# A change to a kernel

A Trainium2 kernel in Tile. Each change is traced through the code before it is run; then its result is given, and at the end why.

## The inputs

From the reference program:

~~~python
kernel_name = 'mk_adj_ffn_d2_adj_256_b86f90'
~~~

The reference program's inputs, by name, type and shape:

~~~text
x: float32 [128, 64, 256]
adj: float32 [128, 64, 64]
L0_gnn_gamma: float32 [256]
L0_gnn_beta: float32 [256]
L0_gnn_W_self: float32 [256, 256]
L0_gnn_W_neigh: float32 [256, 256]
L0_ffn_W1: float32 [256, 1024]
L0_ffn_b1: float32 [1024]
L0_ffn_Wg: float32 [1024, 8]
L0_ffn_bg: float32 [8]
L0_ffn_Wd: float32 [8, 1024, 256]
L0_ffn_bd: float32 [8, 256]
L1_gnn_W: float32 [256, 256]
L1_gnn_a: float32 [512, 1]
L1_gnn_gamma: float32 [256]
L1_gnn_beta: float32 [256]
L1_ffn_W_gat: float32 [256, 16]
L1_ffn_att_src: float32 [4, 4]
L1_ffn_att_dst: float32 [4, 4]
L1_ffn_b_gat: float32 [16]
L1_ffn_ln_gamma: float32 [16]
L1_ffn_ln_beta: float32 [16]
L1_ffn_W1: float32 [4, 256, 512]
L1_ffn_b1: float32 [4, 512]
L1_ffn_W2: float32 [4, 512, 256]
L1_ffn_b2: float32 [4, 256]
L1_ffn_edge_index: int32 [2, 1048576]
~~~

## The kernel

This version passes the check below. Parts that the changes do not touch are left out, as marked.

~~~python
# ... lines 1 to 5 stand in the diff
from concourse.masks import make_identity
from concourse._compat import with_exitstack
F32 = mybir.dt.float32
I32 = mybir.dt.int32
U32 = mybir.dt.uint32
U8 = mybir.dt.uint8
BF16 = mybir.dt.bfloat16
AF = mybir.ActivationFunctionType
ALU = mybir.AluOpType
AX = mybir.AxisListType
PSUM = bass.MemoryType.PSUM
DRAM = bass.MemoryType.DRAM
P = 128
NT = 64
N = P * NT
D = 256
GR = 4
PART = 2
FIRST, SECOND, COMBINE, TABLES = 2 * PART, 2 * PART + 1, 3 * PART + 1, 4 * PART + 2
RING = COMBINE - SECOND + 1
NG = NT // GR
NSLOT = 72
SURE = 68
EPS = 1e-5
NEG = -9000000000000000.0
HALVES = (slice(0, 64), slice(64, 128))
HEADS = 4
NEXP = 4
HC = HEADS * NEXP
CH = HEADS + HC
SUB = 2
NSUB = 64
PER = SUB * NSUB
# ... lines 39 to 48 left out
NB = 16
HB = NT // NB
ET = 9
LIST = NB * ET
PL = 24
NPC = 3
RK = 8
BEHIND = 4
PARTS = 2
ROUTED = 4 * PARTS
DENSE = NG - ROUTED
RT = ROUTED // PARTS * GR
PAIRS = RT + 3
# ... lines 62 to 96 left out
):
    nc = tc.nc
    V, S = nc.vector, nc.scalar
    FD = f0_w1.shape[1]
    NH = FD // P
    E0 = f0_wg.shape[1]
# ... lines 103 to 108 left out
    def row(ap):
# ... lines 110 to 114 left out
    const = ctx.enter_context(tc.tile_pool(name="const", bufs=1, reuse_waits="tile"))
# ... lines 116 to 122 left out
    def root_of_bits(dst, v, guess, work):
        V.tensor_scalar(work.bitcast(I32), v.bitcast(I32), 1, None, ALU.logical_shift_right)
        V.tensor_scalar(guess.bitcast(I32), work.bitcast(I32), -1.0, float(0x5F3759DF), ALU.mult, ALU.add)
        for j in range(3):
            V.tensor_tensor(work, guess, v, ALU.mult)
            V.scalar_tensor_tensor(work, work, -0.5, guess, ALU.mult, ALU.mult)
            V.scalar_tensor_tensor(dst if j == 2 else guess, work, 1.5, guess, ALU.add, ALU.mult)
    def moments(raw, sm, df, var):
        V.tensor_tensor(sm, raw[:, :, :, 1], raw[:, :, :, 4], ALU.add)
        V.tensor_tensor(df, raw[:, :, :, 1], raw[:, :, :, 4], ALU.subtract)
        V.tensor_tensor(var, raw[:, :, :, 2], raw[:, :, :, 5], ALU.add)
        V.scalar_tensor_tensor(df, df, 0.25, df, ALU.mult, ALU.mult)
        V.scalar_tensor_tensor(var, var, 1.0 / D, df, ALU.mult, ALU.add)
# ... lines 136 to 148 left out
    dram = ctx.enter_context(tc.tile_pool(name="dram", bufs=1, space=DRAM))
    left = dram.tile([n_left, P, PER], F32, name="left")
    hrows = dram.tile([E0 * N, FD], F32, name="hrows")
    yrows = dram.tile([NSLOT * P, D], F32, name="yrows")
    psel = const.tile([P, NT], F32, name="psel")
    row_y = const.tile([P, NT], I32, name="row_y")
# ... lines 155 to 159 left out
    def pairs_equal(pool, numbers, of, k, n, name):
        o = pool.tile([P, k // 2, n, 2], BF16, name=name)
        shape = [P, k // 2, n, 2]
        V.tensor_tensor(
            o,
            numbers.unsqueeze(1).to_broadcast(shape),
            of.rearrange("p (j e) -> p j e", e=2).unsqueeze(2).to_broadcast(shape),
            ALU.is_equal,
# ... lines 168 to 173 stand in the diff
            self.iota = []
            for n, name in ((P, "iota_l"), (NT, "iota_h")):
                wi = pool.tile([P, n, 2], BF16, name=name)
                nc.gpsimd.iota(
                    wi, pattern=[[1, n], [0, 2]], base=0, channel_multiplier=0, allow_small_or_imprecise_dtypes=True
                )
                self.iota.append(wi)
            self.before = pool.tile([P, P], BF16, name="before")
            nc.gpsimd.memset(self.before, 1.0)
            nc.gpsimd.affine_select(
                self.before,
                self.before,
                pattern=[[1, P]],
                compare_op=ALU.is_gt,
                fill=0.0,
                base=0,
                channel_multiplier=-1,
            )
            self.nth = pool.tile([P, PL], F32, name="nth")
# ... lines 193 to 270 left out
        def finish(self, pool):
            work = pool.tile([P, n_extra * PER + 2 * NB * PL], F32, name="work")
# ... lines 273 to 351 left out
            V.tensor_copy(sorted_keys["row"], some)
# ... lines 353 to 362 left out
            V.tensor_scalar(ri, bits, 21, 128, ALU.logical_shift_right, ALU.bitwise_and)
            V.tensor_tensor(some, some, ri, ALU.bitwise_or)
            V.tensor_copy(sorted_keys["pieces"][:, :, :, 2], some)
    late = ctx.enter_context(ExitStack())
    with tc.tile_pool(name="w0", bufs=1, reuse_waits="tile") as w0, tc.tile_pool(name="kp", bufs=1, reuse_waits="tile") as kp:
        w1 = w0.tile([P, 2, FD], F32, name="w1")
        b1 = w0.tile([P, NH], F32, name="b1")
        nc.scalar.dma_start(b1, f0_b1.rearrange("(q p) -> p q", p=P))
        wg = w0.tile([P, NH, 32], F32, name="wg")
        nc.gpsimd.memset(wg, 0.0)
        nc.scalar.dma_start(wg[:, :, 0:E0], f0_wg.rearrange("(q p) e -> p q e", p=P))
        bg = w0.tile([P, 1], F32, name="bg")
        nc.gpsimd.memset(bg, 0.0)
        nc.scalar.dma_start(bg[0:E0, :], f0_bg.rearrange("(e o) -> e o", o=1))
        sel = w0.tile([P, E0], F32, name="sel")
        V.tensor_reduce(sel, ident.rearrange("p (j e) -> p e j", j=4)[:, 0:E0, :], AX.X, ALU.add)
# ... lines 379 to 384 stand in the diff
            V.memset(order[:, e : e + 1], float(E0 - e))
        pos = w0.tile([P, NT], I32, name="pos")
        with tc.tile_pool(name="bg1", bufs=1, reuse_waits="tile") as bg1, tc.tile_pool(
            name="psg0", bufs=1, space=PSUM, reuse_waits="tile"
        ) as psg0:
            keys = Keys(kp)
            def hidden(zT, hTs):
                for q in range(NH):
                    hT = bh.tile([P, GR * P], F32, name="hT")
                    hTs.append(hT)
# ... lines 395 to 399 left out
                    gelus.append(S.activation(hT, ph, AF.Gelu, bias=b1[:, q : q + 1]).ins)
                    yield
            gelus = []
            with tc.tile_pool(name="b2", bufs=1, reuse_waits="tile") as b2, tc.tile_pool(
                name="bh", bufs=NH + 2, reuse_waits="tile"
            ) as bh, tc.tile_pool(name="bg2", bufs=2, reuse_waits="tile") as bg2, tc.tile_pool(
                name="psb", bufs=2, space=PSUM
            ) as psb, tc.tile_pool(name="psa", bufs=3, space=PSUM) as psa, tc.tile_pool(
                name="kc", bufs=1, reuse_waits="tile"
            ) as keys.work:
# ... lines 410 to 457 left out
                M = PART * GR
                fac = bg1.tile([P, n_parts + 2, 4, M], F32, name="fac")
                shift = bg1.tile([P, n_parts + 2, 2, M], F32, name="shift")
                found = {}
                def next_found(i):
                    found[i] = bg2.tile([P, 2, M, 6], F32, name="raw"), bg2.tile([P, 2, M], F32, name="deg")
                    V.memset(found[i][0], 1.0)
                    V.memset(found[i][1], 1.0)
                def look(part, i):
                    raw, deg = found[i]
# ... lines 468 to 484 left out
                def make(i):
                    raw, deg = found.pop(i)
                    sm, df, var = (bg2.tile([P, 2, M], F32, name=n) for n in ("sm", "df", "var"))
                    ve, guess, work = (bg2.tile([P, 4, M], F32, name=n) for n in ("ve", "guess", "work"))
# ... lines 489 to 496 left out
                    last = V.scalar_tensor_tensor(to[:, 2:4, :], deg, 0.0, to[:, 2:4, :], ALU.not_equal, ALU.mult)
                    first_made.append(last.ins)
                first_made = []
                def graph(g):
# ... lines 501 to 504 left out
                    for k in range(GR):
                        S.activation(
# ... lines 507 to 510 left out
                            scale=f[:, 1, m + k : m + k + 1],
# ... lines 512 to 565 left out
                    S.activation(sp, sp, AF.Exp, scale=-1.0)
# ... lines 567 to 569 left out
                    raw = found[i + 1][0]
                    for k in range(GR):
                        V.bn_stats(raw[:, 0, m + k, :], x[:, GR * g + k, :])
                    yield
                before = keys.before
                ones = bg1.tile([P, P], BF16, name="ones")
                nc.gpsimd.memset(ones, 1.0)
                base = bg1.tile([P, E0], F32, name="base")
                for e in range(E0):
                    V.memset(base[:, e : e + 1], float(e * N))
                iota_s = bg1.tile([P, NSLOT], F32, name="iota_s")
# ... lines 581 to 586 stand in the diff
                V.memset(run[:, 0, 0, :], 0.0)
                sends = []
                def alone(send):
                    for other in sends:
                        tc.declare_no_dep(send.ins, other, reason="no two write the same row")
                    sends.append(send.ins)
                def gated(g):
                    i, m = g // PART + 2, g % PART * GR
                    zT = b2.tile([P, 2, GR * P], F32, name="zT")
                    zs = []
                    with tc.issue_after(gelus[-3]) if gelus else ExitStack():
                        for k in range(GR):
                            z = b2.tile([P, D], F32, name=f"z{k}")
                            S.activation(
# ... lines 601 to 604 left out
                                scale=fac[:, i, 0, m + k : m + k + 1],
# ... lines 606 to 616 left out
                    def turned(q):
# ... lines 618 to 631 left out
                    l4 = bh.tile([P, GR * P], F32, name="hT")
# ... lines 633 to 645 left out
                    sm = bg2.tile([P, GR], F32, name="psum")
# ... lines 647 to 663 left out
                    pk = psg0.tile([P, GR * P], F32, name="ms")[:, 0 : GR * E0]
# ... lines 665 to 677 left out
                    for k in range(GR):
                        t = GR * g + k
                        alone(
                            nc.gpsimd.indirect_dma_start(
                                hrows, bass.IndirectOffsetOnAxis(ap=pos[:, t : t + 1], axis=0), rows[:, k, :], None
# ... lines 683 to 685 left out
                def chain(*of):
                    for v in of:
                        yield from v
                next_found(-1)
                for _ in look(0, -1):
                    pass
                make(-1)
                next_found(0)
# ... lines 694 to 699 stand in the diff
                        yield
                        make(i)
                        yield
                        if i + 2 < n_parts:
                            yield from look(i + 2, i + 1)
                    streams = []
                    if i < n_parts + 1:
                        streams.append((factors(), 6))
                    gs = range(PART * i, PART * i + PART)
                    if i < n_parts:
                        streams.append((chain(*map(graph, gs)), 15 * PART))
                    if i >= 2:
                        streams.append((chain(*(gated(g - 2 * PART) for g in gs)), 17 * PART))
                    if i == 1:
                        with tc.issue_after(first_made[-1]):
                            for e in range(E0):
                                nc.sync.dma_start(
# ... lines 717 to 722 stand in the diff
                    mix(streams)
                    if i == n_parts - 1:
                        for e in range(E0):
                            nc.sync.dma_start(wd[:, e], f0_wd[e].rearrange("(q p) f -> p q f", p=P))
            with tc.tile_pool(name="bg3", bufs=1, reuse_waits="tile") as bg3:
                pk = psg0.tile([P, GR * P], F32, name="ms")
                nc.tensor.matmul(pk[:, 0:E0], ones, run[:, NG, 0, :], start=True, stop=True)
                full = bg3.tile([P, E0], I32, name="full")
                V.tensor_scalar(full, pk[:, 0:E0], float(P - 1), None, ALU.add)
                V.tensor_scalar(full, full, 7, None, ALU.logical_shift_right)
                tiles = bg3.tile([P, E0], F32, name="tiles")
                V.tensor_copy(tiles, full)
                end = bg3.tile([P, E0], F32, name="end")
# ... lines 736 to 784 stand in the diff
                shift = bg3.tile([P, E0], F32, name="shift_y")
                V.tensor_scalar(shift, tiles, float(P), -float(N), ALU.mult, ALU.add)
                V.tensor_tensor(shift, shift, up, ALU.subtract)
                V.tensor_copy(row_y, posf)
                for e in range(E0):
                    V.tensor_scalar(move, posf, at[:, e : e + 1], up[:, e : e + 1], ALU.is_ge, ALU.mult)
                    last = V.tensor_tensor(row_y, row_y, move, ALU.add).ins
                    if e < E0 - 1:
                        V.tensor_scalar(move, posf, float((e + 1) * N), shift[:, e : e + 1], ALU.is_ge, ALU.mult)
                        last = V.tensor_tensor(row_y, row_y, move, ALU.add).ins
        keep = ctx.enter_context(tc.tile_pool(name="keep", bufs=1, side="right", reuse_waits="tile"))
        sorted_keys["pieces"] = keep.tile([P, NB, PL, NPC], BF16, name="pieces")
        for name in ("row", "tile"):
            sorted_keys[name] = keep.tile([P, NB, PL], BF16, name=f"key_{name}")
# ... lines 799 to 806 stand in the diff
                    return of_keys.enter_context(tc.tile_pool(name=name, bufs=bufs, reuse_waits="tile", **more))
                bm, keys.work, keys.twice = pool("bm", 1), pool("kw", 1), pool("kt", 2)
                keys.psum, psl = pool("psp", 1, space=PSUM), pool("psl", 1, space=PSUM)
# ... lines 810 to 815 stand in the diff
                        if t % GR == 0:
                            ssl = slice(t, t + GR)
                            _, at = nc.values_load_multi_w_load_instructions(
                                slot_row[0:1, ssl],
                                engines=(mybir.EngineType.SP,),
                                min_val=0,
                                max_val=E0 * N - P,
                                skip_runtime_bounds_check_because=why,
                            )
                            _, ex = nc.values_load_multi_w_load_instructions(
                                slot_e[0:1, ssl],
                                engines=(mybir.EngineType.SP, mybir.EngineType.PE),
                                min_val=0,
# ... lines 829 to 836 stand in the diff
                        h = loaded.pop(t)
                        hT = turned[t] = bt.tile([P, NH, P], F32, name="hTt")
                        for i in range(0, NH, GR):
# ... lines 840 to 844 left out
                            S.copy(hT[:, i : i + GR, :].rearrange("p q n -> p (q n)"), th)
                    for t in range(first, min(first + 2, end)):
                        load(t)
                    turn(first)
                    for t in range(first, end):
                        if t + 2 < end:
# ... lines 851 to 857 stand in the diff
                        for q in range(NH):
                            nc.tensor.matmul(
                                py,
                                hT[:, q, :],
                                wd[:, bass.ds(e, 1), q, :].rearrange("p e f -> p (e f)"),
                                start=(q == 0),
                                stop=(q == NH - 1),
# ... lines 865 to 871 stand in the diff
                w2r = c0.tile([P, 2, 64], F32, name="w2r")
                wgat = c0.tile([P, 2, 32], F32, name="wgat")
                V.memset(wgat, 0.0)
                def weights():
                    nc.sync.dma_start(wx[:, :, 1 : D + 1], g1_w.rearrange("(c p) f -> p c f", p=P))
                    nc.sync.dma_start(wgat[:, :, HEADS:CH], f1_wgat.rearrange("(c p) f -> p c f", p=P))
                    v = c0.tile([P, 2], F32, name="v")
                    for i in range(2):
                        a = bs.tile([P, D], F32, name="bd")
                        nc.sync.dma_start(a, g1_a.rearrange("(i f) o -> i (f o)", i=2)[i : i + 1].to_broadcast([P, D]))
                        yield
                        for c in range(2):
                            pd = bs.tile([P, D], F32, name="y")
                            V.tensor_tensor(pd, wx[:, c, 1 : D + 1], a, ALU.mult)
                            V.tensor_reduce(v[:, c : c + 1] if i else wx[:, c, 0:1], pd, AX.X, ALU.add)
                    V.tensor_copy(w2r, v.unsqueeze(2).to_broadcast([P, 2, 64]))
                    for a, at in ((f1_asrc, 0), (f1_adst, CH)):
                        att = bs.tile([P, D], F32, name="bd")[:, 0:HC]
                        nc.sync.dma_start(att, row(a.rearrange("h c -> (h c)")).to_broadcast([P, HC]))
                        yield
                        pd = bs.tile([P, D], F32, name="y")[:, 0 : 2 * HC].rearrange("p (w c) -> p w c", w=2)
                        V.tensor_tensor(pd, wgat[:, :, HEADS:CH], att.unsqueeze(1).to_broadcast([P, 2, HC]), ALU.mult)
                        V.tensor_reduce(
# ... lines 895 to 909 stand in the diff
                with tc.If(n_more > 0, preferred_fallthrough_block=False):
                    for _ in slots(SURE, NSLOT):
                        pass
    wp = ctx.enter_context(tc.tile_pool(name="w1p", bufs=1, reuse_waits="tile"))
# ... lines 914 to 920 left out
    def load_weights():
# ... lines 922 to 924 left out
        nc.sync.dma_start(b1, f1_b1.rearrange("e (q p) -> p e q", p=P))
        for t, of in ((b2, f1_b2.rearrange("e f -> (e f)")), (bgat, f1_bgat), (lng, f1_lng), (lnb, f1_lnb)):
            nc.sync.dma_start(t, row(of).to_broadcast(t.shape))
# ... lines 928 to 934 stand in the diff
    tdst = dram.tile([N, 2 * HEADS], F32, name="tdst")
    tsrc_t = tsrc.rearrange("(t p) c -> p t c", p=P)
    def factors(g, norm, k):
        s = g + (0, SECOND, COMBINE)[norm]
        i = s % PART * GR + k
        return [facs[s // PART][:, f, norm, i : i + 1] for f in range(3)]
    def scaled(dst, src, g, norm, k):
        scale, shift, mean = factors(g, norm, k)
        if norm == 0:
            S.activation(dst, src, AF.Identity, bias=shift, scale=scale)
        else:
            V.tensor_scalar(dst, src, mean, scale, ALU.subtract, ALU.mult)
# ... lines 947 to 955 left out
    to = {}
# ... lines 957 to 961 left out
    def experts(g, take):
        zT = zTs.pop(g)
        for e in range(NEXP):
            hTs = []
            for q in range(NH1):
# ... lines 967 to 971 left out
                hT = to["hT"]()
# ... lines 973 to 1008 left out
    with ExitStack() as of_c:
        def pool(name, bufs, **more):
            return of_c.enter_context(tc.tile_pool(name=name, bufs=bufs, reuse_waits="tile", **more))
        c1, c2, cf, cz, by = pool("c1", 1), pool("c2", 2), pool("cf", 3), pool("cz", 6), pool("by", GR + 2)
# ... lines 1013 to 1017 left out
        for i in range(2):
            b = c1.tile([P, GR, P], F32, name=f"pb{i}")
            V.memset(b, 0.0)
            pbs.append(b)
            wh = c1.tile([P, GR, D + 2], F32, name=f"wh{i}")
# ... lines 1023 to 1029 stand in the diff
            ys = []
            for k in range(GR):
                t = GR * g + k
                y = by.tile([P, D], F32, name="yin")
                nc.gpsimd.indirect_dma_start(
                    y, None, yrows, bass.IndirectOffsetOnAxis(ap=row_y[:, t : t + 1], axis=0)
                )
                ys.append(y)
            if PART <= g <= FIRST:
                ahead = made["factors"]
            elif FIRST < g <= 2 * FIRST:
                ahead = made["scores"]
# ... lines 1042 to 1063 left out
        def first(g):
# ... lines 1065 to 1124 left out
        def combine(g):
            hp = ring[:, g % RING]
            hn = cz.tile([P, GR, D], F32, name="z")
            for k in range(GR):
                scale, _, mean = factors(g, 1, k)
# ... lines 1130 to 1141 left out
        def tables(g):
# ... lines 1143 to 1146 left out
            hT = psc.tile([P, D + 1], F32, name="ph")[:, 0:P]
            for c in range(2):
                for k in range(GR):
                    nc.tensor.matmul(
                        hT[32 * k : 32 * k + 32, :],
# ... lines 1152 to 1156 left out
            h4 = c2.tile([P, P], F32, name="h4")
            S.copy(h4, hT)
# ... lines 1159 to 1162 left out
            rows = hps[:, 0 : 32 * GR].rearrange("p (k c) -> p k c", c=32)
            tsl = slice(GR * g, GR * g + GR)
            V.tensor_copy(ts[:, tsl, :], rows[:, :, 0:CH])
            V.tensor_copy(td[:, tsl, 0:HEADS], rows[:, :, CH : CH + HEADS])
# ... lines 1167 to 1183 stand in the diff
                "zT": lambda: zp1.tile([P, 2, GR * P], F32, name="zT"),
                "hT": lambda: hc.tile([P, GR * P], F32, name="hT"),
                "ph": lambda: psc.tile([P, GR * P], F32, name="p2"),
                "py": lambda: psc.tile([P, D + 1], F32, name="pw")[:, 0:D],
                "y": lambda: by.tile([P, D], F32, name="yin"),
# ... lines 1189 to 1195 stand in the diff
                V.memset(made["raw"], 0.0)
                V.memset(made["eps"], EPS)
            streams = []
            for of, by_steps in ((back, 0), (combine, COMBINE), (tables, TABLES), (second, SECOND), (first, FIRST)):
                if 0 <= s - by_steps < NG:
                    streams.append((of(s - by_steps), 2 if of == second and s % 2 else 0))
            if s == TABLES + 1:
                with tc.issue_after(made["sent"]):
                    load_weights()
            r = 0
            while streams:
                streams = [(st, at) for st, at in streams if at > r or next(st, s) is None]
# ... lines 1208 to 1221 left out
    e1 = ctx.enter_context(tc.tile_pool(name="e1", bufs=1, reuse_waits="tile"))
    acc = e1.tile([P, CH, NT], F32, name="acc")
    iota = e1.tile([P, P], F32, name="iota")
# ... lines 1225 to 1231 left out
    def prologue(tz, pool):
# ... lines 1233 to 1247 left out
        up = pool.tile([P, NT, HEADS], F32, name="up")
# ... lines 1249 to 1255 left out
        last = pool.tile([P, CH], F32, name="last")
# ... lines 1257 to 1259 left out
        nc.gpsimd.iota(iota_i, pattern=[[1, P]], base=0, channel_multiplier=0)
        V.tensor_copy(iota, iota_i)
        nc.gpsimd.iota(
            own_p, pattern=[[0, 1]], base=0, channel_multiplier=1, allow_small_or_imprecise_dtypes=True
# ... lines 1264 to 1326 left out
    def sort(b, pool, psum):
        at = pool.tile([P, PL, ET], BF16, name="at")
# ... lines 1329 to 1342 left out
        pk = psum.tile([P, NPC * ET], F32, name="ps")
# ... lines 1344 to 1354 left out
        found = pool.tile([P, NPC, ET], F32, name="found")
# ... lines 1356 to 1376 left out
    def edges_of_lists(pool, psum, td3):
        behind = 3
        fss, fds, made, rows = {}, {}, {}, {}
# ... lines 1380 to 1389 left out
                got = ahead.tile([P, CH], F32, name="got")
# ... lines 1391 to 1395 left out
                    to = pool.tile([P, ET, P], BF16, name="to")
# ... lines 1397 to 1442 left out
    ahead = ctx.enter_context(tc.tile_pool(name="ahead", bufs=5, reuse_waits="tile"))
    zp2 = ctx.enter_context(tc.tile_pool(name="zp2", bufs=1, reuse_waits="tile"))
    hp = ctx.enter_context(tc.tile_pool(name="hp", bufs=8, reuse_waits="tile"))
    yp = ctx.enter_context(tc.tile_pool(name="yp", bufs=6, reuse_waits="tile"))
# ... lines 1447 to 1452 left out
            "hT": lambda: hp.tile([P, GR * P], F32, name="hT"),
            "ph": lambda: psum.tile([P, GR * P], F32, name="ph"),
            "py": lambda: psy.tile([P, D], F32, name="py"),
            "y": lambda: yp.tile([P, D], F32, name="y"),
        }
    with tc.tile_pool(name="pp", bufs=1, reuse_waits="tile") as pp, tc.tile_pool(name="pse", bufs=4, space=PSUM, reuse_waits="tile") as pse, tc.tile_pool(
        name="psy", bufs=2, space=PSUM
    ) as psy, tc.tile_pool(name="psm", bufs=1, space=PSUM, reuse_waits="tile") as psm:
# ... lines 1461 to 1472 left out
        none = e1.tile([P, D], F32, name="none")
        nc.gpsimd.memset(none, 0.0)
        for of in (prologue(to["tz"], pp), sort(lists[0], pp, psm), sort(lists[1], pp, psm)):
            for _ in of:
                next(units)
    with tc.tile_pool(name="ei", bufs=2, reuse_waits="tile") as eip, tc.tile_pool(name="em", bufs=1, reuse_waits="tile") as emp, tc.tile_pool(
# ... lines 1479 to 1532 left out
    gp = ctx.enter_context(tc.tile_pool(name="gp", bufs=1, reuse_waits="tile"))
    psf = ctx.enter_context(tc.tile_pool(name="psf", bufs=4, space=PSUM))
    psy = ctx.enter_context(tc.tile_pool(name="psy", bufs=2, space=PSUM))
# ... lines 1536 to 1575 left out
        rs, guess, work = (of(name) for name in ("rs", "guess", "work"))
# ... lines 1577 to 1599 left out
        to = gate[:, :, t0:t1]
# ... lines 1601 to 1624 left out
        row = pool.tile([P, NEXP, RT], F32, name="row")
# ... lines 1626 to 1632 left out
        end = pool.tile([P, NEXP + 1], F32, name="end")
# ... lines 1634 to 1638 left out
        first = pool.tile([P, NEXP], F32, name="first")
# ... lines 1640 to 1645 left out
            at = pool.tile([P, RT], F32, name="at")
# ... lines 1647 to 1654 left out
        past = pool.tile([P, PAIRS, NEXP], F32, name="past")
# ... lines 1656 to 1661 left out
        ex = pool.tile([P, PAIRS], F32, name="ex")
# ... lines 1663 to 1686 left out
    sz = ctx.enter_context(tc.tile_pool(name="sz", bufs=2, reuse_waits="tile"))
    sending = send(0, sz)
    with tc.tile_pool(name="ga", bufs=1, reuse_waits="tile") as ga, tc.tile_pool(
        name="em", bufs=2, reuse_waits="tile"
    ) as emp, tc.tile_pool(name="psm", bufs=1, space=PSUM, reuse_waits="tile") as psm:
        before = ga.tile([P, P], BF16, name="before")
        ones = ga.tile([P, P], BF16, name="ones")
# ... lines 1694 to 1698 left out
        for v, pattern, row, base, op in (
            (before, [[1, P]], -1, 0, ALU.is_gt),
            (of_tile, [[RT, NEXP], [1, RT]], -1, 0, ALU.is_gt),
            (of_tile, [[-RT, NEXP], [0, RT]], 1, 0, ALU.is_ge),
            (of_all, [[-RT, NEXP]], 1, 0, ALU.is_ge),
            (of_all, [[RT, NEXP]], -1, RT, ALU.is_gt),
# ... lines 1705 to 1708 left out
        iota_s = ga.tile([P, PAIRS], F32, name="iota_s")
# ... lines 1710 to 1723 left out
        steps = routes()
        zeros = ((h, i) for h in range(PARTS) for i in range(PAIRS))
        for taken, _ in enumerate(edges_of_lists(emp, psm, td3)):
# ... lines 1727 to 1739 left out
        for _ in steps:
# ... lines 1741 to 1762 left out
    with tc.tile_pool(name="gd", bufs=1, reuse_waits="tile") as gd:
        steps = gates(gd, 0, T0, {})
        for _ in sending:
# ... lines 1766 to 1768 left out
        for _ in steps:
# ... lines 1770 to 1773 left out
    f2 = ctx.enter_context(tc.tile_pool(name="f2", bufs=2, reuse_waits="tile"))
    fb = ctx.enter_context(tc.tile_pool(name="fb", bufs=2, reuse_waits="tile"))
    fa = ctx.enter_context(tc.tile_pool(name="fa", bufs=7, reuse_waits="tile"))
# ... lines 1777 to 1808 left out
        of = [(h, i) for h in range(PARTS) for i in range(PAIRS)]
# ... lines 1810 to 1847 left out
        got, ys = {}, {}
# ... lines 1849 to 1866 left out
    stored = kept()
    with tc.tile_pool(name="fp", bufs=3, reuse_waits="tile") as fp:
# ... lines 1869 to 1874 left out
    for _ in moves[1]:
        pass
    steps = back(PARTS - 1)
    for n, _ in enumerate(units):
# ... lines 1879 to 1881 left out
    for of in (stored, steps):
        for _ in of:
# ... lines 1884 to 1913 left out
_OUTS = [((128, 64, 256), "float32")]
def kernel(**inputs):
# ... lines 1916 to 1922 left out
    for name in _INS:
        a = _np.ascontiguousarray(inputs[name])
        arrays[f"in_{name}_dram"] = a
        args.append(nc.dram_tensor(f"in_{name}_dram", a.shape, _mybir.dt.from_np(a.dtype), kind="ExternalInput").ap())
    for i, (shape, dtype) in enumerate(_OUTS):
        dt = _mybir.dt.from_np(_np.dtype(dtype))
        args.append(nc.dram_tensor(f"out_{i}_dram", shape, dt, kind="ExternalOutput").ap())
# ... lines 1930 to 1932 left out
    got = tuple(r.results[0][f"out_{i}_dram"] for i in range(len(_OUTS)))
    return got[0]
~~~

## The check

Each version is built for the chip and then run in the instruction-level simulator with its race detector on. The run must end, and the outputs must be finite and agree with the reference within bounds. A version can fail by a data race, a semaphore race, a deadlock, NaN or inf, wrong values, a read of memory that it has not written, or a refusal by the build. The simulator fills memory that was never written with NaN and refuses most reads of bytes that still belong to an earlier tile. Tile gives a tile its slot at its first write; tiles of one tag take their slots in the order in which the code first writes them, while other ready work may be reordered; a deadlock over slots is found when the kernel is built. The race detector takes semaphore waits and drains, with what follows from them, as order. Queue order serves between TensorE's matmuls and transposes, except in the row-tile case below; on another engine it does not order a compute instruction's write after an earlier compute instruction's read, whatever the distance. It also counts as data races, when nothing orders them, two engines on one PSUM bank and 32-partition quadrant, reads included; two matmuls from different row tiles of one tiling mode into one bank and quadrant; and two Pool instructions in which different Q7 cores both read or both write the same 16 partitions, the cores being counted from each operand's start partition. A wait on an engine's compute instruction covers its earlier compute instructions. Most reads of SBUF or PSUM bytes last written under another tensor's name are refused, padding included.

## Change 1, to the kernel above

~~~diff
--- before.py
+++ after.py
@@ -1,5 +1,6 @@
 import struct
 from contextlib import ExitStack
+from itertools import islice
 import concourse.bass as bass
 import concourse.tile as tile
 from concourse import mybir
@@ -168,6 +169,19 @@
         )
         return o
     sorted_keys = {}
+    facs = {}
+    def factors_of(raw, eps, work, fac):
+        sm, df, ve, y, w = work
+        moments(raw, sm, df, ve)
+        if eps is None:
+            V.tensor_scalar(ve, ve, EPS, None, ALU.add)
+        else:
+            V.tensor_tensor(ve, ve, eps, ALU.add)
+        scale = fac[:, 0]
+        root_of_bits(scale, ve, y, w)
+        last = V.scalar_tensor_tensor(fac[:, 1], sm, -0.5, scale, ALU.mult, ALU.mult)
+        V.tensor_scalar(fac[:, 2], sm, 0.5, None, ALU.mult)
+        return last.ins
     class Keys:
         def __init__(self, pool):
             self.slots = pool.tile([P, n_slots], F32, name="slots")
@@ -379,6 +393,7 @@
         wd = w0.tile([P, E0, NH, D], F32, name="wd")
         slot_e = w0.tile([P, NSLOT], I32, name="slot_e")
         slot_row = w0.tile([P, NSLOT], I32, name="slot_row")
+        slot_y = wg.rearrange("p q e -> p (q e)")[:, 0:NSLOT].bitcast(I32)
         more_slots = w0.tile([P, 1], I32, name="more_slots")
         order = w0.tile([P, E0], F32, name="order")
         for e in range(E0):
@@ -581,6 +596,13 @@
                 nc.gpsimd.iota(
                     iota_s, pattern=[[1, NSLOT]], base=0, channel_multiplier=0, allow_small_or_imprecise_dtypes=True
                 )
+                of_row = bg1.tile([P, 1], I32, name="of_row")
+                nc.gpsimd.iota(of_row, pattern=[[0, 1]], base=0, channel_multiplier=1)
+                V.tensor_scalar(of_row, of_row, E0 - 1, None, ALU.bitwise_and)
+                e_of_row = bg1.tile([P, 1], F32, name="e_of_row")
+                V.tensor_copy(e_of_row, of_row)
+                own_e = bg1.tile([P, E0], F32, name="own_e")
+                V.tensor_scalar(own_e, iota_s[:, 0:E0], e_of_row, None, ALU.is_equal)
                 none = bg1.tile([P, P], F32, name="none")
                 nc.gpsimd.memset(none, 0.0)
                 run = bg1.tile([P, NG + 1, GR, E0], BF16, name="run")
@@ -694,6 +716,7 @@
                 for _ in look(1, 0):
                     pass
                 chunks = iter(range(n_chunks))
+                zeros = iter(range(0, NSLOT * P, 8 * P))
                 for i in range(n_parts + 2):
                     next_found(i + 1)
                     def factors():
@@ -717,6 +740,13 @@
                                     hrows[e * N : e * N + P, :].rearrange("p (k f) -> p k f", f=P),
                                     none.unsqueeze(1).to_broadcast([P, FD // P, P]),
                                 )
+                    if i >= 2:
+                        with tc.issue_after(gelus[-1]) if gelus else ExitStack():
+                            for at in islice(zeros, 2):
+                                nc.sync.dma_start(
+                                    yrows[at : at + 8 * P, :].rearrange("(p r) (k f) -> p (r k) f", r=8, f=P),
+                                    none.unsqueeze(1).to_broadcast([P, 8 * D // P, P]),
+                                )
                     cs = [next(chunks) for _ in range((0, 1, 1, 2, 1, 2, 1, 2, 3, 3)[i])]
                     if cs:
                         streams.append((chain(*map(keys.collect, cs)), 8 * len(cs)))
@@ -736,49 +766,72 @@
                 V.tensor_copy(end[:, 0:1], tiles[:, 0:1])
                 for e in range(1, E0):
                     V.tensor_tensor(end[:, e : e + 1], end[:, e - 1 : e], tiles[:, e : e + 1], ALU.add)
-                final = bg3.tile([P, E0 + 1], F32, name="final")
-                V.memset(final[:, E0:], 0.0)
-                V.tensor_scalar(final[:, 0:E0], pk[:, 0:E0], float(-P), 0.0, ALU.add, ALU.max)
-                V.tensor_tensor(final[:, 0:E0], final[:, 0:E0], base, ALU.add)
-                steps = bg3.tile([P, E0], F32, name="steps")
-                V.tensor_tensor(steps, final[:, 1:], final[:, 0:E0], ALU.subtract)
-                most = bg3.tile([P, 1], F32, name="most")
-                V.tensor_scalar(most, end[:, E0 - 1 : E0], -1.0, None, ALU.add)
-                V.tensor_scalar(iota_s, iota_s, most, None, ALU.min)
-                past = bg3.tile([P, NSLOT, E0], BF16, name="past")
+                cols = run.rearrange("p g k e -> p (g k e)")
+                for i in range(2):
+                    for j in range(4):
+                        at = j * P + i * E0
+                        nc.tensor.matmul(
+                            pk[:, 8 + 4 * i + j : 9 + 4 * i + j], cols[:, at : at + P], ones[:, 0:1], start=True, stop=True
+                        )
+                full2 = bg3.tile([P, 8], I32, name="full2")
+                V.tensor_scalar(full2, pk[:, 8:16], float(P - 1), None, ALU.add)
+                V.tensor_scalar(full2, full2, 7, None, ALU.logical_shift_right)
+                begun = bg3.tile([P, 2, 4], F32, name="begun")
+                V.tensor_copy(begun.rearrange("p i j -> p (i j)"), full2)
+                new = bg3.tile([P, 4], BF16, name="new")
+                V.tensor_tensor(new, begun[:, 1, :], begun[:, 0, :], ALU.subtract)
+                sofar = bg3.tile([P, 4], BF16, name="sofar")
+                V.memset(sofar[:, 0:1], 0.0)
+                for j in range(1, 4):
+                    V.tensor_tensor(sofar[:, j : j + 1], sofar[:, j - 1 : j], new[:, j - 1 : j], ALU.add)
+                nc.tensor.matmul(pk[:, 16:20], before, new, start=True, stop=False)
+                nc.tensor.matmul(pk[:, 16:20], ones, sofar, start=False, stop=True)
+                final = bg3.tile([P, 2, E0], F32, name="final")
+                V.tensor_scalar(final[:, 0, :], pk[:, 0:E0], float(-P), 0.0, ALU.add, ALU.max)
+                V.tensor_tensor(final[:, 1, :], end, tiles, ALU.subtract)
+                by_e = bg3.tile([P, 2, E0], F32, name="by_e")
+                V.tensor_tensor(by_e, final, own_e.unsqueeze(1).to_broadcast([P, 2, E0]), ALU.mult)
+                bounds = bg3.tile([P, 2], F32, name="bounds")
+                V.tensor_reduce(bounds, by_e, AX.X, ALU.add)
+                V.tensor_tensor(final[:, 0, :], final[:, 0, :], base, ALU.add)
+                vals = bg3.tile([P, 4, 4], BF16, name="vals")
+                V.tensor_copy(vals[:, 0, :], e_of_row.to_broadcast([P, 4]))
+                V.tensor_copy(vals[:, 1, :], begun[:, 0, :])
+                less = bg3.tile([P, 4], F32, name="less")
+                V.tensor_scalar(less, begun[:, 0, :], float(-P), bounds[:, 0:1], ALU.mult, ALU.add)
+                V.tensor_scalar(vals[:, 2, :], less, 0.0, None, ALU.min)
+                V.tensor_scalar(vals[:, 3, :], begun[:, 0, :], bounds[:, 1:2], None, ALU.add)
+                nth = bg3.tile([P, 4], F32, name="nth_slot")
+                V.tensor_scalar(nth, new, -1.0, 1000.0, ALU.add, ALU.mult)
+                V.tensor_tensor(nth, pk[:, 16:20], nth, ALU.subtract)
+                hot = bg3.tile([P, 4, NSLOT], BF16, name="hot")
                 V.tensor_tensor(
-                    past,
-                    iota_s.unsqueeze(2).to_broadcast([P, NSLOT, E0]),
-                    end.unsqueeze(1).to_broadcast([P, NSLOT, E0]),
-                    ALU.is_ge,
+                    hot,
+                    iota_s.unsqueeze(1).to_broadcast([P, 4, NSLOT]),
+                    nth.unsqueeze(2).to_broadcast([P, 4, NSLOT]),
+                    ALU.is_equal,
                 )
-                es = bg3.tile([P, NSLOT], F32, name="es")
-                V.tensor_reduce(es, past, AX.X, ALU.add)
-                V.tensor_copy(slot_e, es)
-                most_row = bg3.tile([P, NSLOT], F32, name="most_row")
-                by_e = bg3.tile([P, NSLOT, E0], F32, name="by_e")
-                for to, of in ((iota_s, tiles), (most_row, steps)):
-                    V.tensor_tensor(by_e, past, of.unsqueeze(1).to_broadcast([P, NSLOT, E0]), ALU.mult)
-                    first = bg3.tile([P, NSLOT], F32, name="first")
-                    V.tensor_reduce(first, by_e, AX.X, ALU.add)
-                    if of is tiles:
-                        V.tensor_tensor(to, to, first, ALU.subtract)
-                    else:
-                        V.tensor_scalar(to, first, final[:, 0:1], None, ALU.add)
-                V.scalar_tensor_tensor(es, es, float(N // P), iota_s, ALU.mult, ALU.add)
-                V.scalar_tensor_tensor(es, es, float(P), most_row, ALU.mult, ALU.min)
-                V.tensor_scalar(slot_row, es, 0.0, float(E0 * N - P), ALU.max, ALU.min)
+                of = [pk[0:1, 32 + i * NSLOT : 32 + (i + 1) * NSLOT] for i in range(4)]
+                for i in range(4):
+                    for j in range(4):
+                        nc.tensor.matmul(of[i], vals[:, i, j : j + 1], hot[:, j, :], start=(j == 0), stop=(j == 3))
+                V.tensor_copy(slot_e[0:1, :], of[0])
+                table = bg3.tile([1, 2, NSLOT], F32, name="table")
+                V.tensor_copy(table.rearrange("p i n -> p (i n)"), pk[0:1, 32 + 2 * NSLOT : 32 + 4 * NSLOT])
+                V.scalar_tensor_tensor(table[:, 0, :], of[1], float(P), table[:, 0, :], ALU.mult, ALU.add)
+                V.scalar_tensor_tensor(slot_row[0:1, :], of[0], float(N), table[:, 0, :], ALU.mult, ALU.add)
+                unused = bg3.tile([1, NSLOT], F32, name="unused")
+                V.scalar_tensor_tensor(
+                    unused, iota_s[0:1, :], end[0:1, E0 - 1 : E0], iota_s[0:1, :], ALU.is_ge, ALU.mult
+                )
+                V.tensor_tensor(unused, unused, table[:, 1, :], ALU.add)
+                V.tensor_scalar(slot_y[0:1, :], unused, float(P), None, ALU.mult)
                 V.tensor_scalar(more_slots, end[:, E0 - 1 : E0], float(SURE), None, ALU.is_gt)
-                for t in range(SURE, NSLOT):
-                    nc.sync.dma_start(
-                        yrows[t * P : t * P + P, :].rearrange("p (k f) -> p k f", f=P),
-                        none.unsqueeze(1).to_broadcast([P, D // P, P]),
-                    )
                 at = bg3.tile([P, E0], F32, name="at")
                 V.tensor_scalar(at, tiles, -1.0, 0.0, ALU.add, ALU.max)
                 V.scalar_tensor_tensor(at, at, float(P), base, ALU.mult, ALU.add)
                 up = bg3.tile([P, E0], F32, name="up")
-                V.tensor_tensor(up, at, final[:, 0:E0], ALU.subtract)
+                V.tensor_tensor(up, at, final[:, 0, :], ALU.subtract)
                 posf = bg3.tile([P, NT], F32, name="posf")
                 V.tensor_copy(posf, pos)
                 move = bg3.tile([P, NT], F32, name="move")
@@ -799,8 +852,8 @@
         c0 = late.enter_context(tc.tile_pool(name="c0", bufs=1, side="right", reuse_waits="tile"))
         if True:
             with tc.tile_pool(name="bs", bufs=3, reuse_waits="tile") as bs, tc.tile_pool(
-                name="bt", bufs=3, reuse_waits="tile"
-            ) as bt, tc.tile_pool(name="bz", bufs=3, reuse_waits="tile") as bz, tc.tile_pool(
+                name="bt", bufs=2, reuse_waits="tile"
+            ) as bt, tc.tile_pool(name="be", bufs=2, reuse_waits="tile") as be, tc.tile_pool(name="bz", bufs=3, reuse_waits="tile") as bz, tc.tile_pool(
                 name="psy", bufs=2, space=PSUM, reuse_waits="tile"
             ) as psy, tc.tile_pool(name="pst", bufs=4, space=PSUM, reuse_waits="tile") as pst, ExitStack() as of_keys:
                 def pool(name, bufs, **more):
@@ -810,6 +863,31 @@
                 keys.ps = psl.tile([P, NT], F32, name="cnt_ps")
                 steps, counts = keys.finish(bm), keys.count()
                 why = "there are E0 experts, and no tile of theirs is past the last"
+                stores, gathers = [], []
+                def apart(made, others):
+                    for other in others:
+                        tc.declare_no_dep(made.ins, other, reason="no two touch the same row")
+                def early():
+                    fac = None
+                    for t in range(FIRST * GR):
+                        i = t % (PART * GR)
+                        if i == 0:
+                            raw, fac = raws1[t // (PART * GR)], facs[t // (PART * GR)]
+                        while done < t + E0 - 1:
+                            yield
+                        y = be.tile([P, D], F32, name="yearly")
+                        got = nc.gpsimd.indirect_dma_start(
+                            y, None, yrows, bass.IndirectOffsetOnAxis(ap=row_y[:, t : t + 1], axis=0)
+                        )
+                        gathers.append(got.ins)
+                        yield
+                        yield
+                        V.scalar_tensor_tensor(x[:, t, :], y, psel[:, t : t + 1], x[:, t, :], ALU.mult, ALU.add)
+                        V.bn_stats(raw[:, 0, i, :], x[:, t, :])
+                        if i == PART * GR - 1:
+                            yield
+                            facs["last"] = factors_of(raw, None, [m[:, None, :] for m in mfs], fac)
+                        yield
                 def slots(first, end):
                     found, loaded, turned = {}, {}, {}
                     def load(t):
@@ -829,8 +907,15 @@
                                 max_val=E0 - 1,
                                 skip_runtime_bounds_check_because=why,
                             )
+                            _, to = nc.values_load_multi_w_load_instructions(
+                                slot_y[0:1, ssl],
+                                engines=(mybir.EngineType.SP,),
+                                min_val=0,
+                                max_val=(NSLOT - 1) * P,
+                                skip_runtime_bounds_check_because=why,
+                            )
                             for k in range(GR):
-                                found[t + k] = at[k], ex[k]
+                                found[t + k] = at[k], ex[k], to[k]
                         h = loaded[t] = bz.tile([P, FD], F32, name="hin")
                         nc.sync.dma_start(h, hrows[bass.ds(found[t][0], P), :])
                     def turn(t):
@@ -851,7 +936,7 @@
                             load(t + 2)
                         if t + 1 < end:
                             turn(t + 1)
-                        e, hT = found.pop(t)[1], turned.pop(t)
+                        (_, e, to), hT = found.pop(t), turned.pop(t)
                         bd = bs.tile([P, D], F32, name="bd")
                         nc.sync.dma_start(bd, f0_bd[bass.ds(e, 1), :].to_broadcast([P, D]))
                         py = psy.tile([P, D], F32, name="py")
@@ -865,7 +950,9 @@
                             )
                         y = bs.tile([P, D], F32, name="y")
                         add_bd = V.tensor_tensor(y, py, bd, ALU.add).ins
-                        nc.sync.dma_start(yrows[t * P : t * P + P, :], y)
+                        stored = nc.sync.dma_start(yrows[bass.ds(to, P), :], y)
+                        apart(stored, stores + gathers)
+                        stores.append(stored.ins)
                         yield add_bd
                 n_more = nc.values_load(more_slots[0:1, 0:1], min_val=0, max_val=1)
                 wx = c0.tile([P, 2, D + 1], F32, name="wx")
@@ -895,15 +982,21 @@
                             wgat[:, :, at : at + HEADS], pd.rearrange("p w (h c) -> p w h c", c=NEXP), AX.X, ALU.add
                         )
                     yield
-                more = weights()
+                raws1 = [c0.tile([P, 1, PART * GR, 6], F32, name=f"raw_{i}") for i in range(FIRST // PART)]
+                for i in range(FIRST // PART):
+                    facs[i] = c0.tile([P, 3, 1, PART * GR], F32, name=f"fac_{i}")
+                mfs = [c0.tile([P, PART * GR], F32, name=f"mf_{i}") for i in range(5)]
+                more, back_early = weights(), early()
                 for t, unit in enumerate(slots(0, SURE)):
+                    done = t
                     with tc.issue_after(last):
+                        next(back_early, None)
                         next(counts, None)
                         next(counts if t % 2 else steps, None)
                     if t >= SURE - 8:
                         next(more, None)
                     last = unit
-                for of in (steps, counts, more):
+                for of in (steps, counts, more, back_early):
                     for _ in of:
                         pass
                 of_keys.close()
@@ -928,7 +1021,6 @@
     n_steps = NG + TABLES
     d1 = ctx.enter_context(tc.tile_pool(name="d1", bufs=1, reuse_waits="tile"))
     zp1 = ctx.enter_context(tc.tile_pool(name="zp1", bufs=1, reuse_waits="tile"))
-    facs = {}
     ts = d1.tile([P, NT, CH], F32, name="ts")
     td = d1.tile([P, NT, 2 * HEADS], F32, name="td")
     tsrc = dram.tile([N, CH], F32, name="tsrc")
@@ -1023,7 +1115,7 @@
             V.memset(wh[:, :, D + 1 : D + 2], 1.0)
             whs.append(wh)
         ring = c1.tile([P, RING, GR, D + 1], F32, name="ring")
-        made = {}
+        made = {"factors": facs.pop("last")}
         def raw_stats(norm, k, src):
             V.bn_stats(made["raw"][:, norm, s % PART * GR + k, :], src)
         def back(g):
@@ -1167,17 +1259,9 @@
             made["sent"] = nc.sync.dma_start(tsrc_t[:, tsl, :], ts[:, tsl, :]).ins
             yield
         def make_factors(i):
-            shape = [P, 3, PART * GR]
-            raw = made["raw"]
-            sm, df, ve, y, w = (c2.tile(shape, F32, name=f"mf{j}") for j in range(5))
-            moments(raw, sm, df, ve)
-            V.tensor_tensor(ve, ve, made["eps"], ALU.add)
+            work = [c2.tile([P, 3, PART * GR], F32, name=f"mf{j}") for j in range(5)]
             fac = facs[i] = cf.tile([P, 3, 3, PART * GR], F32, name="fac")
-            scale = fac[:, 0]
-            root_of_bits(scale, ve, y, w)
-            last = V.scalar_tensor_tensor(fac[:, 1], sm, -0.5, scale, ALU.mult, ALU.mult)
-            V.tensor_scalar(fac[:, 2], sm, 0.5, None, ALU.mult)
-            made["factors"] = last.ins
+            made["factors"] = factors_of(made["raw"], made["eps"], work, fac)
         to.update(
             {
                 "two": False,
@@ -1189,7 +1273,7 @@
             }
         )
         g, n = 0, -1
-        for s in range(n_steps):
+        for s in range(FIRST, n_steps):
             if s % PART == 0:
                 made["raw"] = c2.tile([P, 3, PART * GR, 6], F32, name="raw")
                 made["eps"] = c2.tile([P, 3, PART * GR], F32, name="eps")
~~~

### Trace

**1. Hunks in order.**
- `islice` is imported. `facs` is made earlier in the function, and `factors_of` is taken out of `make_factors`.
- `slot_y` is an I32 view of 72 words of `wg`.
- `of_row`, `e_of_row` and `own_e` are added in `bg1`.
- `zeros` gives `yrows` clears inside the part loop.
- The slot table is rebuilt with matmuls into `pk` columns 8 to 319. The `yrows` clears at its end go.
- `bt` drops from 3 to 2 buffers, and `be` is added with 2.
- `early()` gathers from `yrows` during the slot loop.
- A third register load is added, and the store goes to `bass.ds(to, P)` with `apart`.
- `raws1`, `facs[0..1]` and `mfs` are added in `c0`.
- `made` starts from `facs.pop("last")`, `make_factors` is shortened, and the step loop starts at FIRST.

**2. Matmuls into `pk`.** It is [128, 512] fp32, one bank. With E0 = 8, `cols` has 17·4·8 = 544 columns. The last slice (j=3, i=1) is 392:520, ending with `run[:, NG, 0, :]`. Row c of the output is tile c//8 of block j, expert c%8. `begun[:, 0]` is the ceiling of the count before the tile, and `begun[:, 1]` the same one tile later. That `run` is cumulative for each k inside a group is written in lines left out. The totals matmul on `run[:, NG, 0, :]` supports it at group ends only.

**3. Do the start flags destroy a sum?** The Trainium skill's PSUM page says that the first flag clears bits, not data, over a bank and the quadrants written. The only multi-matmul groups are 16:20 and the four `of[i]`. The eight column sums come before `full2`, hence before `new`, hence before group 16:20. Every `of` matmul needs `hot`, which needs `nth`, which reads 16:20. Within `of`, all the matmuls write one bank of one tile, where TensorE instructions get queue order, so each group j=0..3 closes before the next i. No start lands inside an open group. All use K=128, so there are no differing row tiles. Columns end at 32+4·72 = 320, inside 512.

**4. Numbers.** `new` is 0 or 1, because a tile adds at most 128 tokens to an expert. `before[k, m]` is 1 for m > k, so 16:20 holds the number of slots opened earlier. With new=0, `nth` becomes the count plus 1000 and matches none of 0..71. With new=1 it is the ordinal. In bf16, `vals` carries e ≤ 7, begun ≤ 64, min(final−128·begun, 0) ≥ −127 and a slot index ≤ 71, all exact. Recombined, the row is e·8192 + min(final, 128·begun), the old clamped row. `slot_y` is (begun + end − tiles)·128. An ordinal past the total has zero sums and gets its own iota·128, so destinations stay a permutation and fit max_val 71·128. `final[:, 0, :]` gets `base` only after `by_e` reads it, and `up` then uses the old meaning.

**5. Operands.** The STTs that read `of[0]` or `of[1]` have that one PSUM input and `table` from SBUF. `table` is copied from PSUM in one instruction with one input. The matmul operands are all bf16. Partition 0 alone is written in `slot_e`, `slot_row` and `slot_y`, and the loads read `[0:1, ssl]`. `wg` holds NH·32 words. The hT loop steps q by GR=4, so NH ≥ 4 and there are at least 128 words for 72. Earlier gate reads of `wg` are tracked under the same tile.

**6. Clears of `yrows`.** `range(0, 9216, 1024)` gives 9 chunks. i runs 2..9, taking two each, so chunks run out at i=6. Partition p covers 8 rows of 256, as 16 runs of 128, which matches `none` broadcast to [P, 16, P]. All 72 tiles are written before any store, and `apart` names only stores and gathers, so the store after clear order stays tracked.

**7. Can a gather read a slot not yet stored?** Tile t gathers once `done >= t + 7`. The tokens of tiles 0..t number 128(t+1). The slots opened are at most floor((128(t+1)+8·127)/128) = t+8, ordinals up to t+7. For t=0 that is slot 7, for t=8 slot 15, for t=15 slot 22. `done = t` is set after the generator yields, with the store already traced. A token with pos ≥ `at` is served by the last slot, which opens exactly when the count passes `at`, so the final shift does not move it to a later slot. The gather itself keeps its dependencies on all earlier stores, as no exemption is declared for it.

**8. Can a later store overwrite rows being gathered?** `apart(stored, stores + gathers)` removes the order. A later store has ordinal ≥ t+8 and another 128-row tile, since `slot_y` is a permutation. The bytes are disjoint. Stores among themselves are disjoint likewise, including slots 68..71 in the `If`. The later `back` gathers are not exempted and wait for all.

**9. Buffers and cycles.** `bt` with 2: at trip t, hT(t) and hT(t+1) live. `turn(t+2)` is written in the next trip, after the matmuls of t. At t=66 `turn(67)` is the last. `be` has one live tile at a time, used two yields after its gather. The Vector consumer waits for a gather, which waits for stores whose adds precede it. No cycle is seen.

**10. Hand-over to the next phase.** `early` covers 16 tiles. At i=7 `factors_of` fills `facs[0]`, then `facs[1]`. All 8 `bn_stats` columns of each `raw` are written first. `first(0..3)` uses norm 0 with s//2 = 0 or 1, and shape [P, 3, 1, 8] serves index norm 0. Norm 1 starts at s=5, `facs[2]`, made inside the loop. `back(4)` takes `made["factors"]`, now from `pop("last")`, set because `back_early` is drained. `back(5)` wants `made["scores"]`, whose writer is in left-out lines, and `first(0)` still runs at s=4. The memsets of `raw` and `eps` are unconditional at even s, so s=4 has them. `x` receives its update once per tile: 0..15 early, the rest in `back`. `c0` also holds `wgat`, needed by `tables`.

**11. Space.** `be` adds 2 KiB while `bt` gives back one hTt of at least 2 KiB. `c0` grows by 384+192+160 = 736 bytes. The totals cannot be formed, and neither can the SP register count (four more per group).

**12. Weighing.** No definite fault was met. The riskiest access is the gather beside unordered dynamic stores, closed by `while done < t + E0 - 1` with the permuted `slot_y`. Residual risks are the detector's view of an indirect read, space or registers, and the unseen writes of `run`. A pass is the forecast.

Verdict before the run: it passes the check (chance of passing: 77 in 100).

### Result

The version passed the check. It also gave the right result on a Trainium2 chip.

## Why change 1 passed

A near version was refused by the build:

~~~text
ValueError: Not enough space for pool "kc" with 6.5 kb per partition, max_allocated=0 in MemoryType.SB. There was 5.9375 kb per partition left
  Pool allocated at kernel.py:421
  line 2012, in kernel: kernel_body(tc, *args)
~~~

From that version to this one (the hunks that bear on the fault; 4 others are left out):

~~~diff
--- before.py
+++ after.py
@@ -393,5 +394,5 @@
         slot_e = w0.tile([P, NSLOT], I32, name="slot_e")
         slot_row = w0.tile([P, NSLOT], I32, name="slot_row")
-        slot_y = w0.tile([P, NSLOT], I32, name="slot_y")
+        slot_y = wg.rearrange("p q e -> p (q e)")[:, 0:NSLOT].bitcast(I32)
         more_slots = w0.tile([P, 1], I32, name="more_slots")
         order = w0.tile([P, E0], F32, name="order")
@@ -596,6 +597,4 @@
                     iota_s, pattern=[[1, NSLOT]], base=0, channel_multiplier=0, allow_small_or_imprecise_dtypes=True
                 )
-                iota_m = bg1.tile([P, NSLOT], F32, name="iota_m")
-                V.tensor_scalar(iota_m, iota_s, -1000.0, None, ALU.add)
                 of_row = bg1.tile([P, 1], I32, name="of_row")
                 nc.gpsimd.iota(of_row, pattern=[[0, 1]], base=0, channel_multiplier=1)
@@ -796,9 +803,10 @@
                 V.tensor_scalar(vals[:, 3, :], begun[:, 0, :], bounds[:, 1:2], None, ALU.add)
                 nth = bg3.tile([P, 4], F32, name="nth_slot")
-                V.scalar_tensor_tensor(nth, new, -1000.0, pk[:, 16:20], ALU.mult, ALU.add)
+                V.tensor_scalar(nth, new, -1.0, 1000.0, ALU.add, ALU.mult)
+                V.tensor_tensor(nth, pk[:, 16:20], nth, ALU.subtract)
                 hot = bg3.tile([P, 4, NSLOT], BF16, name="hot")
                 V.tensor_tensor(
                     hot,
-                    iota_m.unsqueeze(1).to_broadcast([P, 4, NSLOT]),
+                    iota_s.unsqueeze(1).to_broadcast([P, 4, NSLOT]),
                     nth.unsqueeze(2).to_broadcast([P, 4, NSLOT]),
                     ALU.is_equal,
~~~

The tightest place is the SBUF space left when `kc` opens inside `w0` and `bg1`. The near version was refused there: 6.5 − 5.9375 = 0.5625 KiB, or 576 bytes. Its two extra tiles, `slot_y` in `w0` and `iota_m` in `bg1`, are [P, 72] of 4-byte elements, 288 bytes each, together exactly 576. By that count `kc` now fits with nothing over.

The line that holds is `slot_y = wg.rearrange("p q e -> p (q e)")[:, 0:NSLOT].bitcast(I32)`. The gate weights are finished when the table is built, and the view stays under the name `wg`, so the order is tracked. Dropping `iota_m` moves the offset into `nth`: `new` = 1 leaves the ordinal, `new` = 0 adds 1000 and matches none of 0..71.

The rule is the builder's space message. That the `yrows` accesses are sound comes from the code: after tile t at most t+8 slots are open, and `while done < t + E0 - 1` waits for slot t+7. Later stores exempted by `apart` go to other tiles, since `slot_y` is a permutation.

The trace in hindsight. The forecast was right. Steps 7 and 8 decided it, and their counts recompute: ordinals to 7, 15 and 22 for t = 0, 8 and 15.

Step 4 is false in "min(final−128·begun, 0) ≥ −127": a count of 129 gives `final` 1 and later `begun` 2, so −255. bf16 still holds it, and `hot` discards that row.

Step 11 counted `be`, `bt` and `c0` but left out `w0` and `bg1`, where the near version broke; 576 bytes decided it.

The result settles the doubts over space, registers and the indirect read. Steps 2 and 10 rested on left-out lines for `run` and `made["scores"]`; NH ≥ 4 in step 5 was inferred from the loop step.

To carry over. When a change adds small tiles to pools that stay open around later pools, add their bytes at the last pool to open in each nest inside them, and for a view that reuses a dead tile check that its last reader comes before the first new write.
